# A change to a kernel

A Trainium2 kernel in Tile. Each change is traced through the code before it is run; then its result is given, and at the end why.

## The inputs

From the reference program:

~~~python
kernel_name = 'mk_conv_preact_d4_conv_nchw1024_54e504'
~~~

The reference program's inputs, by name, type and shape:

~~~text
x: float32 [1, 1024, 64, 64]
L0_conv_log_A: float32 [64]
L0_conv_dt_w: float32 [1, 64]
L0_conv_dt_b: float32 [1]
L0_conv_ln_w: float32 [64, 64]
L0_conv_ln_b: float32 [64, 64]
L1_conv_weight: float32 [1024, 1024]
L1_conv_bias: float32 [1024, 1]
L2_conv_in_proj_w: float32 [3072, 1024]
L2_conv_in_proj_b: float32 [3072]
L2_conv_dw_w: float32 [1024, 1, 3]
L2_conv_dw_b: float32 [1024]
L2_conv_dbc_w: float32 [34, 1024]
L2_conv_dbc_b: float32 [34]
L2_conv_A_log: float32 [2, 8]
L2_conv_Dparam: float32 [2]
L2_conv_mobius: float32 [2, 4]
L2_conv_out_proj_w: float32 [1024, 1024]
L2_conv_out_proj_b: float32 [1024]
L3_conv_weight: float32 [1024, 1024]
L3_conv_bias: float32 [1024, 1]
~~~

## The kernel

This version passes the check below. Parts that the changes do not touch are left out, as marked.

~~~python
from contextlib import ExitStack
import numpy as np
import concourse.bass as bass
import concourse.tile as tile
from concourse import mybir
from concourse._compat import with_exitstack
F32 = mybir.dt.float32
BF16 = mybir.dt.bfloat16
I32 = mybir.dt.int32
AF = mybir.ActivationFunctionType
ALU = mybir.AluOpType
AX = mybir.AxisListType
PSUM = bass.MemoryType.PSUM
DRAM = bass.MemoryType.DRAM
P = 128
C = 1024
HW = 64
N = HW * HW
CT = C // P
NB = 8
FB = N // NB
TPB = FB // P
NT = N // P
R = FB // HW
# ... lines 25 to 29 left out
LT = LC - S
NK = -(-N // LT)
# ... lines 32 to 36 left out
W1, WX, WR, WG, WO, W3 = range(6)
NW = 3
KH = CT // 2
OG = 2
NG = KH // OG
NP = NB // 2
QB = FB // 2
# ... lines 44 to 48 left out
HN = N // 2
T0 = HN // P
TR = HW // 2
TW = HW // T0
CH = 2
NPIECE = T0 // 4
_PAR = [("b1", CT), ("bin", OI), ("dww", 3 * CT), ("dwb", CT), ("bout", CT), ("b3", CT),
        ("logA", 2), ("lnw", NT), ("lnb", NT), ("dtw", T0), ("dtb", 1),
        ("Alog", S), ("D", 1), ("mob", 4 * HEADS), ("dbcb", HEADS * NF)]
_CST = [("ident", P), ("fold", LC), ("same", P), ("upto", LC), ("far", LC), ("eye", LC), ("eye8", S),
        ("spec", NF2), ("from", 1), ("to", NK), ("group", P), ("row", P),
        ("gx", NT), ("gy", NT), ("flip", 7)]
def _columns(spec):
    at, out = 0, {}
# ... lines 63 to 69 left out
def tile_net(ctx: ExitStack, tc: tile.TileContext, x, par_d, cst_d, w_d, w2_d, dbcw_d, out):
    nc = tc.nc
    const = ctx.enter_context(tc.tile_pool(name="const", bufs=1))
    psum = ctx.enter_context(tc.tile_pool(name="psum", bufs=2, space=PSUM))
    gemm = [None]
    def ps_tp(name):
        return psum.tile([P, FB], F32, tag="tp", name=name)
    dram = ctx.enter_context(tc.tile_pool(name="dram", bufs=1, space=DRAM))
    def ps_tile(tag, bufs, name):
        pool = psum if tag == "tp" else phase[0]
        return pool.tile([P, FB], F32, tag=tag, bufs=bufs, name=name)
    x0_d, x1_d, x2_d = (dram.tile([C, N], F32, name=f"x{i}_d") for i in range(3))
    s_d = [[[dram.tile([P, KH * OG * P], F32, name=f"s{m}_{g}_{i}_d") for i in range(4)]
            for g in range(NG)] for m in range(NW)]
    s2_d = {m: dram.tile([7, 7, P, 2 * QO], F32, name=f"s2_{m}_d") for m in (WG, WO, W3)}
    res_d = dram.tile([C, N], F32, name="res_d")
    tok_d = dram.tile([HEADS * N + NSPEC, DH + NF2], F32, name="tok_d")
    y_d = dram.tile([HEADS * N + P * NK, DH], F32, name="y_d")
# ... lines 88 to 93 left out
    def pcol(name, i, rows=P):
        at = PAR[name].start + i
        return par[:rows, at : at + 1]
    X = [None] * NB
    places = [2, 3, 0, 1]
    def load(nb, d):
        at = places.pop(0)
        places.append(at)
        X[nb] = image[:, :, at * FB : (at + 1) * FB]
        nc.sync.dma_start(X[nb], d[:, nb * FB : (nb + 1) * FB].rearrange("(ct p) n -> p ct n", p=P))
    def save(nb, d):
        nc.scalar.dma_start(d[:, nb * FB : (nb + 1) * FB].rearrange("(ct p) n -> p ct n", p=P), X[nb])
    small = ctx.enter_context(tc.tile_pool(name="small", bufs=2))
    images = ExitStack()
    xpool = images.enter_context(tc.tile_pool(name="xres", bufs=1))
    image = xpool.tile([P, CT, HN], F32, name="image")
    E_ = mybir.EngineType
    stats = const.tile([P, CT, NB, 6], F32, name="stats")
# ... lines 112 to 116 left out
    def finish_of(steps):
        while True:
            try:
                next(steps)
            except StopIteration as stop:
                return stop.value
    def rsqrt(v, n, name, rows=P):
        r = small.tile([P, CT], F32, tag="rs_r", name=f"{name}_r")[:rows, :n]
        t = small.tile([P, CT], F32, tag="rs_t", name=f"{name}_t")[:rows, :n]
# ... lines 126 to 132 left out
    def moments(name, ct0=0, n=CT):
        mv = small.tile([P, 2, CT], F32, tag="gn_mv", name=f"{name}_mv")
# ... lines 135 to 139 left out
    def norm_steps(name, mean, var, n=CT, layernorm=False):
        def tile_(what):
            return small.tile([P, CT], F32, tag=f"gn_{what}", name=f"{name}_{what}")[:, :n]
# ... lines 143 to 152 left out
        v, bias = tile_("v"), tile_("bias")
# ... lines 154 to 161 left out
        nc.vector.scalar_tensor_tensor(bias, centre, -1.0, scale, ALU.mult, ALU.mult)
        return scale, bias
    src = const.tile([P, NK], I32, name="src")
    dst_ = const.tile([P, NK], I32, name="dst")
    nc.vector.tensor_copy(src, cst[:, CST["from"]].to_broadcast([P, NK]))
    nc.vector.tensor_copy(dst_, cst[:, CST["to"]])
    diag = const.tile([P, LC], F32, name="diag")
    nc.vector.tensor_scalar(diag, cst[:, CST["eye"]], pcol("D", 0), None, ALU.mult)
    with tc.tile_pool(name="spec", bufs=1) as sp:
# ... lines 171 to 227 left out
    def sort_work():
        eng, bits = nc.vector, 7
        flip = cst[: HEADS * NT, CST["flip"]]
        def compare(t, new, bit):
# ... lines 232 to 234 left out
            rows, _, w = t.shape
# ... lines 236 to 256 left out
        def turn_over(t, new):
            rows, _, w = t.shape
# ... lines 259 to 263 left out
            nc.scalar.copy(new.rearrange("p c w -> p (c w)"), pt[:w, : 2 * rows])
# ... lines 265 to 294 left out
        for h in range(HEADS):
            r0, full = h * LC + S, (NK - 1) * LT
            perm = perm_d[h * N : (h + 1) * N]
            for idx in (src, dst_):
                nc.gpsimd.dma_start(idx[r0 : r0 + LT, : NK - 1],
                                  perm[:full].rearrange("(k r) o -> r (k o)", r=LT))
                nc.gpsimd.dma_start(idx[r0 : r0 + N - full, NK - 1 :], perm[full:])
    coming = [None]
    def sort_on(quiet, n=2):
        for _ in range(n):
            was = coming[0]
            if was is None or (was == "compare" and not quiet):
                return
            coming[0] = next(order, None)
            if "turn" in (was, coming[0]):
                return
    def pause(n, first=None):
        yield first
        for _ in range(n - 1):
            yield
    def sum_weights(m, pool, dma, parts=2, lag=(0, 0)):
        half = KH * OG * P // parts
        for g, at in ((g, slice(i * half, (i + 1) * half)) for g in range(NG) for i in range(parts)):
            def t(name, src=None):
                w = pool.tile([P, half], F32, tag=f"s_{name}", name=f"s{m}_{g}_{name}_{at.start}", bufs=1)
                if src is not None:
# ... lines 321 to 333 left out
    def sum_weights2(m, pool, dma, width=P, lag=(0, 0)):
# ... lines 335 to 337 left out
        for c in range(2 * QO // width):
            at = slice(c * width, (c + 1) * width)
            w = pool.tile([P, 7, 4, width], F32, tag="s2", name=f"s2_{m}_{c}", bufs=1)
# ... lines 341 to 359 left out
    mean0 = const.tile([P, CT], F32, name="mean0")
    sum0 = const.tile([P, CT, 2 * NPIECE], F32, name="sum0")
    sq0 = const.tile([P, CT, 2 * NPIECE], F32, name="sq0")
    with tc.issue_after(exp_ln.ins), tc.tile_pool(name="l0x", bufs=2) as lx, \
            tc.tile_pool(name="l0x2", bufs=1) as lx2, \
            tc.tile_pool(name="wsum0", bufs=1, side="right") as wsum0, \
            tc.tile_pool(name="l0", bufs=2) as l0, tc.tile_pool(name="ps0", bufs=2, space=PSUM) as ps0, \
            tc.manual_schedule(engines={E_.DVE, E_.Activation, E_.Pool, E_.PE, E_.SP}):
        NU, NI = CT // CH * 2, CT // CH * 2 * NPIECE
# ... lines 369 to 390 left out
        for t in range(T0):
            nc.gpsimd.tensor_scalar(dtm[:, t, :], cst[:, CST["row"]], pcol("dtw", t), None, ALU.mult)
# ... lines 393 to 395 left out
        nmean0 = l0.tile([P, CT], F32, name="nmean0", bufs=1)
        make_scores()
        def unit_stats(u, some):
            c, h = divmod(u, 2)
            for j in some:
                k, i = divmod(j, 4)
                nc.vector.bn_stats(stats[:, c * CH + k, 4 * h + i, :], half(u)[:, k, i * FB : (i + 1) * FB])
# ... lines 403 to 410 left out
        def normalize(n):
            u, j = divmod(n, 4)
            q, k = divmod(j, CH)
            scale, bias = norms[u // 2]
            xn[n] = l0.tile([P, 2, TR, HW // 4], F32, tag=f"xn{k}", name=f"xn{n}")
            part = half(u)[:, k, :].rearrange("p (r a g w) -> p a g r w", r=TR, a=2, g=2)[:, q]
            nc.scalar.activation(xn[n], part, AF.Identity, bias=bias[:, k : k + 1], scale=scale[:, k : k + 1])
# ... lines 418 to 420 left out
        def turn_in(i, share):
            u, g = divmod(i, NPIECE)
            XT[i] = l0.tile([P, 4, CH * P], F32, tag="xt", name=f"xt{i}", bufs=10)
            for b in range(2):
                pt = ps_tp(f"xpt{i}_{b}")
# ... lines 426 to 430 left out
                for j in range(2):
                    at = (u % 2) * T0 + 4 * g + 2 * b + j
                    to, ps = XT[i][:, 2 * b + j, :], pt[:, j * CH * P : (j + 1) * CH * P]
                    if 2 * b + j in share:
                        nc.vector.tensor_scalar(to, ps, pcol("lnw", at), pcol("lnb", at), ALU.mult, ALU.add)
                    else:
                        nc.scalar.activation(to, ps, AF.Identity, bias=pcol("lnb", at), scale=pcol("lnw", at))
        def row_dt(i):
            u, g = divmod(i, NPIECE)
            if g == 0:
                PD[u] = ps0.tile([P, FB], F32, tag="pd", name=f"pd{u}")
# ... lines 442 to 444 left out
        def decay(u, step):
            if step == 0:
# ... lines 447 to 450 left out
                nc.scalar.activation(e, v, AF.Abs, bias=pcol("dtb", 0))
                nc.scalar.activation(e, e, AF.Exp, scale=-1.0)
                nc.scalar.activation(m, v, AF.Relu, bias=pcol("dtb", 0))
                nc.scalar.activation(e, e, AF.Ln, bias=1.0)
# ... lines 455 to 457 left out
            else:
                A[u] = ps0.tile([P, FB], F32, tag="a", name=f"a{u}")
# ... lines 460 to 473 left out
        def turn_back(i):
            PB[i] = []
            for k in range(CH):
                pb = ps0.tile([P, 4, P], F32, tag="pb", name=f"pb{i}_{k}")
                for j in range(4):
                    nc.tensor.transpose(pb[:, j, :], XT[i][:, j, k * P : (k + 1) * P], ident)
                PB[i].append(pb)
        def add_up(i):
            u, g = divmod(i, NPIECE)
            c, h = divmod(u, 2)
            for k in range(CH):
                part = half(u)[:, k, :].rearrange("p (r g q j) -> p g r q j", r=TR, g=4, q=4)[:, g]
                at = h * NPIECE + g
                ps = PB[i][k].rearrange("p j (r q) -> p r q j", r=TR)
                nc.vector.scalar_tensor_tensor(part, ps, 1.0, part, ALU.mult, ALU.add,
                                               accum_out=sum0[:, c * CH + k, at : at + 1])
        def squares(u, j, g=None):
# ... lines 491 to 493 left out
            junk = l0.tile([P, HN // 2], BF16, tag="junk", name=f"junk{u}_{j}_{g}", bufs=1)
            if g is None:
                part, at = half(u)[:, k, q * HN // 2 : (q + 1) * HN // 2], h * NPIECE + q
            else:
                part = half(u)[:, k, :].rearrange("p (r w) -> p r w", r=TR)[:, :, 16 * g : 16 * g + 16]
                at = h * NPIECE + g
                junk = junk[:, :FB].rearrange("p (r w) -> p r w", r=TR)
            nc.scalar.activation(junk, part, AF.Square, bias=nmean0[:, ct : ct + 1], accum_out=sq0[:, ct, at : at + 1])
        sums = (None for m in (W1, WX) for _ in sum_weights(m, wsum0, nc.gpsimd, lag=(1, 0)))
# ... lines 503 to 534 left out
        chain = iter(())
        for i in range(NI):
# ... lines 537 to 566 left out
            next(chain, None)
# ... lines 568 to 576 left out
            next(sums, None)
        for _ in sums:
# ... lines 579 to 582 left out
        mean1 = const.tile([P, CT], F32, name="mean1")
        var1 = const.tile([P, CT], F32, name="var1")
        off = l0.tile([P, CT], F32, name="off", bufs=1)
# ... lines 586 to 591 left out
    for nb in range(NB // 2, NB):
        X[nb] = image[:, :, (nb - NB // 2) * FB : (nb - NB // 2 + 1) * FB]
    one_step = ExitStack()
    wpool = one_step.enter_context(tc.tile_pool(name="wts", bufs=5, reuse_waits="tile"))
    gemm.append(one_step.enter_context(tc.tile_pool(name="gemm", bufs=2, space=PSUM)))
    bpool = one_step.enter_context(tc.tile_pool(name="bsets", bufs=KH, reuse_waits="tile"))
    turn_ = [0]
    def b_tile(name, k, pair):
        return bpool.tile([P, FB], F32, tag=name, name=f"{name}_{pair}_{k}")
    def b_sets(B, make, first=False, eng=None):
        def plain(name, row, col):
            B[name] = []
            for k in range(KH):
                t = b_tile(name, k, B["name"])
                make(t, row * KH + k, col)
                B[name].append(t)
        def comb(name, one, two, ks, eng):
            if name not in B:
                B[name] = [b_tile(name, k, B["name"]) for k in range(KH)]
            for k in ks:
                eng.tensor_tensor(B[name][k], B[one][k], B[two][k], ALU.subtract)
        slow = nc.vector if first else eng or nc.gpsimd
        plain("b21", 1, 0)
        yield
        plain("b11", 0, 0)
        yield
        plain("b22", 1, 1)
        yield
        plain("t1", 0, 1)
        comb("t1", "t1", "b11", range(KH), nc.vector)
        yield
        comb("t2", "b22", "t1", range(KH), slow)
        yield
        for name, one, two in (("t3", "t2", "b11"), ("t4", "b21", "t2")):
            for ks in ((0, 1), (2, 3)):
                comb(name, one, two, ks, eng or nc.gpsimd)
                yield
    def weights(m, g, i):
        w = wpool.tile([P, KH, OG * P], F32, tag="w", name=f"w{m}_{g}_{i}")
        d = w_d[m, g, (0, 1, 3)[i]] if i < 3 else s_d[m][g][i - 3]
        with tc.issue_after(last_keep.ins):
            nc.sync.dma_start(w, d.rearrange("p (k o) -> p k o", k=KH))
        return w
    def multiply(m, B, put, add, fine=False):
        for g in range(NG):
            one, two = ("A", "B") if turn_[0] == 0 else ("B", "A")
            turn_[0] ^= 1
            def banks(tag, what):
                return [gemm[-1].tile([P, FB], F32, tag=tag, name=f"mm{what}_{m}_{B['name']}_{g}_{i}")
                        for i in range(OG)]
            def product(to, i, name, fresh):
                w = weights(m, g, i)
                for o in range(OG):
                    for k in range(KH):
                        nc.tensor.matmul(to[o], w[:, k, o * P : (o + 1) * P], B[name][k],
                                         start=(fresh and k == 0), stop=(k == KH - 1),
                                         skip_group_check=True)
                    if fine and o == 0:
                        yield True
            def out(fn, row, col, ps):
                for o in range(OG):
                    fn(row * KH + g * OG + o, col, ps[o])
            b = banks(two, 2)
            yield from product(b, 1, "b21", True)
            out(put, 0, 0, b)
            yield
            a = banks(one, 1)
            yield from product(a, 0, "b11", True)
            out(add, 0, 0, a)
            yield
            b = banks(two, 3)
            yield from product(b, 6, "b22", True)
            out(put, 0, 1, b)
            yield
            yield from product(a, 4, "t2", False)
            out(put, 1, 0, a)
            yield
            b = banks(two, 7)
            yield from product(b, 5, "t3", True)
            out(put, 1, 1, b)
            yield
            yield from product(a, 3, "t1", False)
            out(add, 0, 1, a)
            out(add, 1, 1, a)
            yield
# ... lines 677 to 683 stand in the diff
                if before is not None:
                    before(pairs[i])
# ... lines 686 to 694 stand in the diff
            left = 7 * NG * len(mats)
            for m in mats:
                for half in multiply(m, B, lambda o, c, ps: put(m, o, 2 * pair + c, ps),
                                     lambda o, c, ps: add(m, o, 2 * pair + c, ps), fine):
                    if half:
                        yield True
                        continue
                    if tell:
                        yield False
                    left -= 1
                    next(steps if left < 5 else late, None)
# ... lines 706 to 712 stand in the diff
            sc, bi = scale[:, ct : ct + 1], bias[:, ct : ct + 1]
            nc.scalar.activation(t, X[nb][:, ct, :], AF.Identity, bias=bi, scale=sc)
        return make
    def pointwise(name, m, bias_name, order, src, dst):
        norm = finish_of(norm_steps(f"gn{name}", mean1, var1))
        def before(pair):
            for nb in (2 * pair, 2 * pair + 1):
                if X[nb] is None:
                    load(nb, src)
        def put(m, o, nb, ps):
            part = X[nb][:, o, :]
            nc.vector.scalar_tensor_tensor(part, ps, pcol(bias_name, o), part, ALU.add, ALU.add)
        def add(m, o, nb, ps):
            part = X[nb][:, o, :]
            nc.vector.tensor_tensor(part, ps, part, ALU.add)
            take_stats(nb, o)
        def after(pair):
            for nb in (2 * pair, 2 * pair + 1):
                save(nb, dst)
        yield from run(order, [m], normed(norm), put, add, before, after)
    sum_pool = tc.tile_pool(name="sums", bufs=1, side="right")
    sum1 = sum_pool.__enter__()
    def forget(pairs):
        for pair in pairs:
            X[2 * pair] = X[2 * pair + 1] = None
    EARLY, LATE = [0, 1], [2, 3]
    forget(EARLY)
    order = sort_work()
    coming[0] = next(order)
    sums = (busy for f in (sum_weights(WR, sum1, nc.scalar, lag=(1, 1)),
                               sum_weights2(WG, sum1, nc.scalar, lag=(1, 1))) for busy in f)
    with tc.manual_schedule(engines={E_.DVE, E_.PE, E_.Pool, E_.Activation}):
        for i, _ in enumerate(pointwise("l1", W1, "b1", [3, 2] + EARLY, x0_d, x1_d)):
            busy = next(sums, None) if i % 14 < 13 else None
            sort_on(not busy and 3 < i % 14 < 13)
        for _ in sums:
            pass
    sum_pool.__exit__(None, None, None)
    norm2 = group_norm("gn2")
    def before2(pair):
# ... lines 753 to 758 stand in the diff
        both = pa.tile([P, CT, NV], F32, name="both", bufs=1)
        row = pa2.tile([P, 2 * TPB + 1, HEADS, NF2], F32, name="row", bufs=1)
        carry = pa.tile([P, CT, 2], F32, name="carry", bufs=1)
        end = pa.tile([P, CT], F32, name="end", bufs=1)
        xs, done, accs = {}, {}, {}
        dbcb = par[:, PAR["dbcb"]]
        def tok_rows(t0, q, n, c0, h):
            return tok_d[h * N + t0 : h * N + t0 + q * P, c0 : c0 + n].rearrange("(q p) c -> p q c", p=P)
        def conv(o, nb):
            side = nb % 2
            xo = xs[o]
            n = f"{o}_{nb}"
            cv = psa.tile([P, FB], F32, tag="cv", name=f"cvp{n}", bufs=2)
            if side == 1:
                nc.vector.tensor_copy(carry[:, o, :], xo[:, 2 * FB :])
            at = side * FB
            nc.scalar.activation(cv, xo[:, at : at + FB], AF.Identity, bias=pcol("dwb", o),
                                 scale=pcol("dww", 3 * o))
            for t in (1, 2):
                nc.vector.scalar_tensor_tensor(cv, xo[:, at + t : at + t + FB], pcol("dww", 3 * o + t), cv,
                                               ALU.mult, ALU.add)
            if nb == NB - 1:
                e = end[:, o : o + 1]
                nc.vector.tensor_scalar(e, xo[:, 2 * FB : 2 * FB + 1], pcol("dww", 3 * o), pcol("dwb", o),
                                        ALU.mult, ALU.add)
                nc.vector.scalar_tensor_tensor(e, xo[:, 2 * FB + 1 :], pcol("dww", 3 * o + 1), e,
                                               ALU.mult, ALU.add)
            return o, nb, cv
        def turn(o, nb, cv):
            pair, side = divmod(nb, 2)
            h, c0 = o // KH, (o % KH) * P
            t0 = nb * FB - 1
            n = f"{o}_{nb}"
            xt = pa.tile([P, TPB, NV], F32, tag="xt", name=f"l2xt{n}", bufs=3)
            for q0 in (0, 2):
                pt = ps_tp(f"l2pt{n}_{q0}")[:, : 2 * NV]
                for q in range(2):
                    nc.tensor.matmul(pt[:, q * NV : (q + 1) * NV], cv[:, (q0 + q) * P : (q0 + q + 1) * P],
                                     both[:, o, :], start=True, stop=True)
                nc.scalar.copy(xt[:, q0 : q0 + 2, :].rearrange("p q c -> p (q c)"), pt)
            if pair not in accs:
                accs[pair] = pa.tile([P, 2 * TPB + 1, HEADS * NF], F32, tag="acc", name=f"acc{pair}", bufs=2)
            acc = accs[pair][:, side * TPB : (side + 1) * TPB, :]
            old = acc if nb in done else dbcb.unsqueeze(1).to_broadcast([P, TPB, HEADS * NF])
            done[nb] = True
            nc.gpsimd.tensor_tensor(acc, xt[:, :, P:], old, ALU.add)
            xt = xt[:, :, :P]
            if nb == 0:
                nc.sync.dma_start(tok_d[h * N : h * N + P - 1, c0 : c0 + P], xt[1:, 0, :])
                nc.sync.dma_start(tok_rows(t0 + P, TPB - 1, P, c0, h), xt[:, 1:, :])
            else:
                nc.sync.dma_start(tok_rows(t0, TPB, P, c0, h), xt)
        def put2a(m, o, nb, ps):
            pair, side = divmod(nb, 2)
            if side == 0:
                xs[o] = pa.tile([P, 2 + 2 * FB], F32, tag="xs", name=f"xs{o}_{pair}", bufs=4)
                if pair == 0:
                    nc.vector.memset(xs[o][:, :2], 0.0)
                else:
                    nc.vector.tensor_copy(xs[o][:, :2], carry[:, o, :])
            nc.scalar.copy(xs[o][:, 2 + side * FB : 2 + (side + 1) * FB], ps)
        CONVS = 2
        have, ready, due, due2, due3 = set(), [], [], [], []
        def add2a(m, o, nb, ps):
            pair, side = divmod(nb, 2)
            part = xs[o][:, 2 + side * FB : 2 + (side + 1) * FB]
            nc.vector.tensor_tensor(part, ps, part, ALU.add)
            nc.scalar.activation(part, part, AF.Silu, bias=pcol("bin", o))
            have.add((o, nb))
            if side == 0:
                ready.append((o, nb))
                if (o, nb + 1) in have:
                    ready.append((o, nb + 1))
            elif (o, nb - 1) in have:
                ready.append((o, nb))
        def follow():
# ... lines 835 to 838 left out
            due2[:] = []
            for o, nb, ps in made:
                cv = pa.tile([P, FB], F32, tag="cv", name=f"cv{o}_{nb}", bufs=4)
                nc.scalar.activation(cv, ps, AF.Silu)
                due2.append((o, nb, cv))
            due[:] = ready[:CONVS]
            del ready[:CONVS]
        def finish(pair):
            n = 2 * TPB
            yield
            acc = accs[pair].rearrange("p b (h f) -> p b h f", h=HEADS)
            if pair == NP - 1:
                nc.vector.memset(acc[:, n], 0.0)
                nc.scalar.activation(end, end, AF.Silu)
                pe = ps_tp("end_pt")
                nc.tensor.transpose(pe[:CT, :P], end, ident)
                et = pa.tile([CT, P], F32, name="end_t", bufs=1)
                nc.scalar.copy(et, pe[:CT, :P])
                for h in range(HEADS):
                    nc.sync.dma_start(tok_d[h * N + N - 1 : h * N + N, :DH].rearrange("a (b c) -> (a b) c", c=P),
                                      et[h * KH : (h + 1) * KH, :])
                pz = ps_tp("end_dbc")
                for o in range(CT):
                    nc.tensor.matmul(pz[:1, : HEADS * NF], end[:, o : o + 1], both[:, o, P:], start=(o == 0), stop=(o == CT - 1))
                nc.vector.tensor_tensor(accs[pair][:1, n], pz[:1, : HEADS * NF], dbcb[:1], ALU.add)
                n += 1
            def t(name):
                w = pa.tile([P, 2 * TPB + 1, HEADS], F32, tag=f"sp_{name}", name=f"sp_{name}{pair}", bufs=1)
                return w[:, :n]
            f = acc[:, :n]
            v, m, e, u, d = t("v"), t("m"), t("e"), t("u"), t("d")
            nc.vector.tensor_copy(v, f[:, :, :, 0])
            nc.vector.tensor_scalar(m, v, 0.0, None, ALU.max)
            nc.scalar.activation(e, v, AF.Abs)
            nc.scalar.activation(e, e, AF.Exp, scale=-1.0)
            nc.vector.tensor_scalar(u, e, 1.0, None, ALU.add)
            nc.vector.tensor_scalar(d, u, -1.0, None, ALU.add)
            nc.vector.tensor_tensor(d, e, d, ALU.subtract)
            nc.vector.reciprocal(v, u)
            nc.vector.tensor_tensor(d, d, v, ALU.mult)
            nc.scalar.activation(u, u, AF.Ln)
            nc.vector.tensor_tensor(u, u, d, ALU.add)
            nc.vector.tensor_tensor(u, u, m, ALU.add)
            nc.vector.tensor_copy(row[:, :n, :, HS], u)
            t0 = pair * 2 * FB - 1
            for h in range(HEADS):
                nc.vector.tensor_tensor(row[:, :n, h, h * S : (h + 1) * S], f[:, :, h, 1 : 1 + S],
                                        u[:, :, h].unsqueeze(2).to_broadcast([P, n, S]), ALU.mult)
                c0 = (2 * HEADS + h) * S
                nc.vector.tensor_copy(row[:, :n, h, c0 : c0 + S], f[:, :, h, 1 + S :])
                if pair == 0:
                    nc.sync.dma_start(tok_d[h * N : h * N + P - 1, DH:], row[1:, 0, h, :])
                    nc.sync.dma_start(tok_rows(t0 + P, 2 * TPB - 1, NF2, DH, h), row[:, 1 : 2 * TPB, h, :])
                else:
                    nc.sync.dma_start(tok_rows(t0, 2 * TPB, NF2, DH, h), row[:, : 2 * TPB, h, :])
                if n > 2 * TPB:
                    nc.sync.dma_start(tok_d[h * N + N - 1 : h * N + N, DH:], row[:1, 2 * TPB, h, :])
        forget(LATE)
        with tc.manual_schedule(engines={E_.DVE, E_.PE, E_.Pool, E_.Activation}):
            nc.sync.dma_start(both[:, :, P:], dbcw_d)
            nc.gpsimd.tensor_copy(both[:, :, :P], ident.unsqueeze(1).to_broadcast([P, CT, P]))
            nc.gpsimd.memset(row, 0.0)
            ends, i = iter(()), -1
            for half in run(EARLY + LATE, [WX], normed(norm2), put2a, add2a, before2,
                            last_eng=nc.vector, fine=True, tell=True):
                if half:
                    if due3:
                        turn(*due3.pop(0))
                elif half is False:
                    follow()
                if half is not None:
                    continue
                i += 1
                if i > 14 and i % 14 == 4:
                    ends = finish(i // 14 - 1)
                next(ends, None)
# ... lines 915 to 926 stand in the diff
        for g in (*G2, *B2[0], *B2[1]):
# ... lines 928 to 947 stand in the diff
            nc.gpsimd.indirect_dma_start(
                out=g[:, :], out_offset=None, in_=tok_d[:, :],
                in_offset=bass.IndirectOffsetOnAxis(ap=src[:, k : k + 1], axis=0),
            )
        def step_sums(k):
            steps_[k] = ds = pb.tile([P, LC], F32, tag="ds", name=f"ds{k}")
            nc.scalar.activation(ds, cst[:, CST["upto"]], AF.Identity, scale=rows[k][:, DH + HS : DH + HS + 1])
        def turn_rows(k):
            pr = ps_tp(f"pr{k}")
            R, BC, D = pr[:, :LC], pr[:BW, LC : LC + P + LC], pr[:, 2 * LC + P : 3 * LC + P]
            nc.tensor.matmul(BC, rows[k][:, DH + NF2 - BW :], turn, start=True, stop=True)
            nc.tensor.matmul(R, cst[:, CST["same"]], steps_.pop(k), start=True, stop=True)
            return R, BC, D
        def spread_decay(k, R, BC, D):
            bts, cd = B2[k % 2]
            cts = pb.tile([HS, LC], F32, tag="cts", name=f"cts{k}")
            nc.vector.tensor_copy(cts, BC[64 + 2 * HS : 64 + 3 * HS, P:])
            nc.vector.tensor_copy(bts[:HS], BC[64 : 64 + HS, :P])
            nc.gpsimd.tensor_tensor(cd[:HS], cts.unsqueeze(1).to_broadcast([HS, S, LC]),
                                    eye8.unsqueeze(2).to_broadcast([HS, S, LC]), ALU.mult)
            cj = pb.tile([P, 1], F32, tag="cj", name=f"cj{k}")
            nc.vector.scalar_tensor_tensor(D, R, 1.0, cst[:, CST["eye"]], ALU.mult, ALU.mult,
                                           accum_out=cj)
            nc.vector.scalar_tensor_tensor(D, R, cj, cst[:, CST["far"]], ALU.subtract, ALU.max)
            E = decay_[k] = pb.tile([P, S, LC], F32, tag="E", name=f"E{k}")
            nc.vector.tensor_tensor(E, D.unsqueeze(1).to_broadcast([P, S, LC]),
                                    negA.unsqueeze(2).to_broadcast([P, S, LC]), ALU.mult)
        def cross(k):
            bts, cd = B2[k % 2]
            pg = psb.tile([P, FB], F32, tag="g", name=f"pg{k}")
            nc.tensor.matmul(pg, bts, cd.rearrange("p s t -> p (s t)"), start=True, stop=True)
            return pg
        def weigh(k, pg):
            E = decay_.pop(k)
            Ef = E.rearrange("p s t -> p (s t)")
            nc.vector.tensor_tensor(Ef, Ef, pg, ALU.mult)
            K = pg[:, :LC]
            nc.vector.tensor_reduce(K, E.rearrange("p s t -> p t s"), AX.X, ALU.add)
            for h in range(HEADS):
                at = slice(h * LC, (h + 1) * LC)
                nc.vector.tensor_tensor(G2[k % 2][at, at], K[at], diag[at], ALU.add)
        def apply(k):
            py = psb.tile([P, FB], F32, tag="y", name=f"py{k}")
            nc.tensor.matmul(py, G2[k % 2], rows.pop(k)[:, :DH], start=True, stop=True)
            if k + 1 < NK:
                for h in range(HEADS):
                    nc.scalar.copy(rows[k + 1][h * LC : h * LC + S, :DH], py[h * LC : h * LC + S])
            y = pb.tile([P, DH], F32, tag="y", name=f"y{k}")
            nc.scalar.copy(y, py)
            return y
        def scatter(k, y):
            nc.gpsimd.indirect_dma_start(
# ... lines 1000 to 1018 stand in the diff
            for k in range(-1, NK + 1):
                upto = first + (k + 2) * (total - first) // (NK + 2)
                turned = turn_rows(k + 1) if k + 1 < NK else None
                if k > 0:
                    weigh(k - 1, pgs.pop(k - 1))
                if turned is not None:
                    spread_decay(k + 1, *turned)
                if k + 2 < NK:
                    step_sums(k + 2)
                next_units(upto)
                y = apply(k - 1) if k > 0 else None
                if 0 <= k < NK:
                    pgs[k] = cross(k)
                if k + 1 < NK:
                    nc.scalar.activation(decay_[k + 1], decay_[k + 1], AF.Exp)
                if y is not None:
                    scatter(k - 1, y)
                if 3 < k + 4 < NK:
# ... lines 1037 to 1043 stand in the diff
            next(units, None)
            while silus:
# ... lines 1046 to 1051 stand in the diff
    xq = ctx.enter_context(tc.tile_pool(name="xq", bufs=4, reuse_waits="tile"))
    bq = ctx.enter_context(tc.tile_pool(name="bq", bufs=13, reuse_waits="tile"))
    tq = ctx.enter_context(tc.tile_pool(name="tq", bufs=2, reuse_waits="tile"))
    yq = ctx.enter_context(tc.tile_pool(name="yq", bufs=2, reuse_waits="tile"))
    pq = ctx.enter_context(tc.tile_pool(name="pq", bufs=2, space=PSUM))
    JOB, HALVES = 49, {"C": (0, 0), "Q": (1, 1), "V": (1, 0)}
    def two_steps(jobs, norm, src_d):
        at = {}
        held = {}
        inner = {}
        bank = {}
        def then(slot, f):
            at.setdefault(slot, []).append(f)
        def tile_of(j, name):
            if (j, name) not in held:
                held[j, name] = bq.tile([P, KH, FB], F32, tag="b", name=f"q{name}_{jobs[j][1]}_{jobs[j][2]}")
            return held[j, name]
        def piece(t, row, col):
            return t[:, 2 * row : 2 * row + 2, col * QB : (col + 1) * QB]
        def rows_of(d, row, nb, k0=0, n=KH):
            r0 = (row * KH + k0) * P
            return d[r0 : r0 + n * P, nb * FB : (nb + 1) * FB].rearrange("(k p) n -> p k n", p=P)
        def fetch(d, pair, row, col, key):
            held[key] = t = xq.tile([P, KH, FB], F32, tag="x", name="x" + "_".join(map(str, key)))
            nc.scalar.dma_start(t, rows_of(d, row, 2 * pair + col))
        def less(eng, to, a, b):
            eng.tensor_tensor(to, a, b, ALU.subtract)
        def fill(j, name, row, col, k):
            ct = row * KH + k
            nc.scalar.activation(tile_of(j, name)[:, k], held[j, "x", name][:, k], AF.Identity,
                                 bias=norm[1][:, ct : ct + 1], scale=norm[0][:, ct : ct + 1])
        def comb(j, to, a, b, k):
            less(nc.vector, tile_of(j, to)[:, k], tile_of(j, a)[:, k], tile_of(j, b)[:, k])
        def inner_sum(j, name, i):
            if i == 0:
                for r in range(2):
                    for c in range(2):
                        inner[j, name, f"b{r + 1}{c + 1}"] = piece(tile_of(j, name), r, c)
            t = f"t{i + 1}"
            inner[j, name, t] = tq.tile([P, 2, QB], F32, tag=t, name=f"{t}_{name}_{jobs[j][1]}_{jobs[j][2]}")
            a, b = (("b12", "b11"), ("b22", "t1"), ("t2", "b11"), ("b21", "t2"))[i]
            less(nc.gpsimd, inner[j, name, t], inner[j, name, a], inner[j, name, b])
        def gate(j, name, row, col, k, step):
            m, pair = jobs[j][1:]
            c = tile_of(j, name)
            if step == 0:
                nc.scalar.activation(c[:, k], c[:, k], AF.Silu, bias=pcol("bin", (m - WX) * CT + row * KH + k))
                nc.scalar.activation(c[:, k], c[:, k], AF.Silu)
            elif step == 1:
                pt = ps_tp(f"ypt{pair}_{name}{k}")
                for q in range(TPB):
                    nc.tensor.transpose(pt[:, q * P : (q + 1) * P],
                                        held[j, "y", name][:, q, k * P : (k + 1) * P], ident)
                nc.vector.tensor_tensor(c[:, k], c[:, k], pt, ALU.mult)
            else:
                nc.gpsimd.dma_start(c[:, k : k + 2], rows_of(res_d, row, 2 * pair + col, k, 2), accum_op=ALU.add)
        def load_y(j, name, row, col):
            held[j, "y", name] = t = yq.tile([P, TPB, DH], F32, tag="y", name=f"yq{jobs[j][2]}_{name}")
            nb = 2 * jobs[j][2] + col
            nc.scalar.dma_start(t, y_d[row * N + nb * FB : row * N + (nb + 1) * FB, :].rearrange(
                "(q p) c -> p q c", p=P))
        def quarter_stats(t, row, nb, k):
            nc.vector.bn_stats(stats[:, row * KH + k, nb, :], t[:, k])
        def plan(j):
            kind, m, pair = jobs[j]
            s0 = j * JOB
            final = j == len(jobs) - 1
            order = ORDER_B if kind == "out" else ORDER_A
            def on(slot, f, *a):
                then(s0 + slot, lambda: f(*a))
            if kind != "out":
                for name, row, col, slot, when in (("b11", 0, 0, -25, -14), ("b12", 0, 1, -14, -3),
                                                   ("b21", 1, 0, -10, -1), ("b22", 1, 1, 1, 8)):
                    on(slot, fetch, src_d, pair, row, col, (j, "x", name))
                    for k in range(KH):
                        on(when + k, fill, j, name, row, col, k)
                late = [(1, "t1", "b12", "b11"), (9, "t2", "b22", "t1"), (13, "t3", "t2", "b11"), (27, "t4", "b21", "t2")]
# ... lines 1129 to 1180 left out
            for name, row, col, when in done:
                nb = 2 * pair + col
                if quick:
                    first = {"C": 8, "Q": 30, "V": 37, "Z": 48}[name] if kind == "last" else min(when.values()) - 12
                    on(first, fetch, src_d, pair, row, col, (j, "x", name))
                for k, slot in when.items():
                    o = row * KH + k
                    def one(name=name, nb=nb, row=row, k=k, o=o):
                        c = tile_of(j, name)[:, k]
                        if kind == "last":
                            x = held[j, "x", name][:, k]
                            nc.vector.scalar_tensor_tensor(c, c, pcol("b3", o), x, ALU.add, ALU.add)
                            return
                        nc.scalar.activation(c, c, AF.Silu, bias=pcol("bout", o))
# ... lines 1195 to 1198 left out
                    if kind == "last":
                        on(slot + (0 if final else 2), lambda name=name, nb=nb, k=k, o=o: (
                            nc.sync if final else nc.scalar).dma_start(
                                out[o * P : (o + 1) * P, nb * FB : (nb + 1) * FB], tile_of(j, name)[:, k]))
# ... lines 1203 to 1217 left out
        def emit(j, outer, kind, row, col, ps):
# ... lines 1219 to 1221 left out
            if outer in fresh:
                to = piece(tile_of(j, fresh[outer]), row, col)
                if kind == "put":
                    nc.scalar.copy(to, ps)
                else:
                    nc.vector.tensor_tensor(to, ps, to, ALU.add)
            elif kind == "put" and outer in ("P2", "P7"):
                to = piece(tile_of(j, "C" if outer == "P2" else "V"), row, col)
                nc.vector.tensor_tensor(to, ps, piece(tile_of(j, "Z"), row, col), ALU.add)
            else:
                to = piece(tile_of(j, {"P2": "C", "P6": "Z", "P7": "V", "P4": "V", "P3": "Z"}[outer]), row, col)
                nc.vector.tensor_tensor(to, ps, to, ALU.add)
        def product(j, outer, name):
            _, m, pair = jobs[j]
            (a, block), (b, operand) = SIDES[outer], SIDES[name]
            w = wq.tile([P, 2, QO], F32, tag="w", name=f"wq{m}_{pair}_{outer}{name}")
# ... lines 1238 to 1245 left out
            if new:
                bank[j, outer, tag] = pq.tile([P, OG, QB], F32, tag=tag, name=f"q{m}_{pair}_{outer}{name}")
            ps = bank[j, outer, tag]
            for o in range(OG):
                for k in range(2):
                    nc.tensor.matmul(ps[:, o, :], w[:, k, o * P : (o + 1) * P], rhs[:, k, :],
                                     start=(new and o == 0 and k == 0), stop=(k == 1), skip_group_check=True)
            for kind, row, col in {"P1": [("put", 0, 0)], "P2": [("add", 0, 0)], "P6": [("put", 1, 0)],
                                   "P7": [("put", 1, 1)], "P5": [("put", 0, 1), ("add", 1, 1)],
                                   "P4": [("add", 1, 0)], "P3": [("add", 0, 1)]}[name]:
                emit(j, outer, kind, row, col, ps)
# ... lines 1257 to 1259 left out
        for slot in range(min(at), max(max(at), end + 6) + 1):
# ... lines 1261 to 1269 left out
    with tc.manual_schedule(engines={E_.DVE, E_.PE, E_.Pool, E_.Activation}):
        two_steps([job for pair in range(NP) for job in (("gate", WG, pair), ("out", WO, pair))], norm2, x1_d)
    norm3 = group_norm("gn3")
    with tc.manual_schedule(engines={E_.DVE, E_.PE, E_.Pool, E_.Activation}):
        two_steps([("last", W3, pair) for pair in range(NP)], norm3, x2_d)
# ... lines 1275 to 1282 left out
def _constants():
# ... lines 1284 to 1290 left out
    c[:, CST["upto"]] = (t < S) | (r <= t)
# ... lines 1292 to 1298 left out
    c[:, CST["to"]] = HEADS * N + np.arange(NK)[None, :] * P + p
# ... lines 1300 to 1309 left out
def kernel(**inputs):
# ... lines 1311 to 1319 left out
    par[:, PAR["bin"]] = cols(g["L2_conv_in_proj_b"])
    par[:, PAR["dww"]] = g["L2_conv_dw_w"].reshape(CT, P, 3).transpose(1, 0, 2).reshape(P, 3 * CT)
# ... lines 1322 to 1335 left out
    def halves(w):
        v = w.reshape(2, NG, OG * P, 2, KH, P)
        return v.transpose(1, 0, 3, 5, 4, 2).reshape(NG, 4, P, KH * OG * P)
# ... lines 1339 to 1341 left out
    arrays = {
# ... lines 1343 to 1348 left out
        "dbcw": g["L2_conv_dbc_w"].T.reshape(CT, P, HEADS * NF).transpose(1, 0, 2),
# ... lines 1350 to 1358 left out
~~~

## The check

Each version is built for the chip and then run in the instruction-level simulator with its race detector on. The run must end, and the outputs must be finite and agree with the reference within bounds. A version can fail by a data race, a semaphore race, a deadlock, NaN or inf, wrong values, a read of memory that it has not written, or a refusal by the build. The simulator fills memory that was never written with NaN and refuses most reads of bytes that still belong to an earlier tile. Tile gives a tile its slot at its first write; tiles of one tag take their slots in the order in which the code first writes them, while other ready work may be reordered; a deadlock over slots is found when the kernel is built.

## Change 1, to the kernel above

~~~diff
--- before.py
+++ after.py
@@ -677,7 +677,8 @@
             yield from product(b, 2, "t4", False)
             out(add, 1, 0, b)
             yield
-    def run(pairs, mats, make, put, add, before=None, after=None, last_eng=None, fine=False, tell=False):
+    last_B = [None]
+    def run(pairs, mats, make, put, add, before=None, after=None, last_eng=None, fine=False, tell=False, B=None):
         def sets(i):
             B = {"name": f"{mats[0]}_{pairs[i]}"}
             def steps():
@@ -686,9 +687,12 @@
                 yield from b_sets(B, lambda t, ct, col: make(t, ct, 2 * pairs[i] + col), first=(i == 0),
                                   eng=last_eng if i == len(pairs) - 1 else None)
             return B, steps()
-        B, steps = sets(0)
-        for _ in range(5):
-            next(steps)
+        if B is None:
+            B, steps = sets(0)
+            for _ in range(5):
+                next(steps)
+        else:
+            steps = iter(())
         for i, pair in enumerate(pairs):
             late = steps
             nxt, steps = sets(i + 1) if i + 1 < len(pairs) else (None, iter(()))
@@ -706,7 +710,7 @@
                     yield
             if after is not None:
                 after(pair)
-            B = nxt
+            last_B[0], B = B, nxt
     def normed(norm):
         scale, bias = norm
         def make(t, ct, nb, eng=[0]):
@@ -753,6 +757,22 @@
         for nb in (2 * pair, 2 * pair + 1):
             if X[nb] is None:
                 load(nb, x1_d)
+    rg_pool = tc.tile_pool(name="l2r", bufs=2)
+    rg_pools = [rg_pool.__enter__()]
+    part, silus = {}, []
+    def put2b(m, o, nb, ps):
+        part[o, nb] = rg_pools[-1].tile([P, FB], F32, tag="rg", name=f"rg{o}_{nb}")
+        nc.scalar.copy(part[o, nb], ps)
+    def add2b(m, o, nb, ps):
+        r = part.pop((o, nb))
+        nc.vector.tensor_tensor(r, ps, r, ALU.add)
+        silus.append((o, nb, r))
+    def activate(n):
+        for o, nb, r in silus[:n]:
+            nc.scalar.activation(r, r, AF.Silu, bias=pcol("bin", CT + o))
+        for o, nb, r in silus[:n]:
+            nc.sync.dma_start(res_d[o * P : (o + 1) * P, nb * FB : (nb + 1) * FB], r)
+        del silus[:n]
     with tc.tile_pool(name="l2a", bufs=2) as pa, tc.tile_pool(name="l2a2", bufs=1) as pa2, \
             tc.tile_pool(name="ps2a", bufs=1, space=PSUM) as psa:
         NV = P + HEADS * NF
@@ -915,12 +935,24 @@
                 sort_on(3 < i % 14 < 13 or i > 44)
             while coming[0] is not None:
                 sort_on(True)
+            forget(EARLY)
+            units = run([3, 2] + EARLY, [WR], normed(norm2), put2b, add2b, before2, fine=True, B=last_B[0])
+            total, first, given = NP * 2 * NG * 7, 11, 0
+            def next_units(upto):
+                nonlocal given
+                if given < upto:
+                    given += 1
+                    next(units, None)
             while ready or due or due2 or due3:
                 follow()
+                for _ in range(2):
+                    next_units(6)
+                activate(len(silus))
             for _ in finish(NP - 1):
                 pass
-    with tc.tile_pool(name="l2r", bufs=9) as prg, tc.tile_pool(name="l2g", bufs=5) as pgat, tc.tile_pool(name="l2b", bufs=2) as pb, tc.tile_pool(name="l2h", bufs=1) as ph, \
+    with tc.tile_pool(name="l2r2", bufs=8) as prg, tc.tile_pool(name="l2g", bufs=5) as pgat, tc.tile_pool(name="l2b", bufs=2) as pb, tc.tile_pool(name="l2h", bufs=1) as ph, \
             tc.tile_pool(name="ps2b", bufs=1, space=PSUM) as psb:
+        rg_pools.append(prg)
         G2 = [ph.tile([P, P], F32, name=f"G{i}") for i in range(2)]
         B2 = [(ph.tile([MW, P], F32, name=f"bts{i}"), ph.tile([MW, S, LC], F32, name=f"cd{i}"))
               for i in range(2)]
@@ -928,20 +960,6 @@
             nc.gpsimd.memset(g, 0.0)
         eye8 = cst[: HEADS * S, CST["eye8"]]
         turn = cst[:, CST["ident"].start : CST["fold"].stop]
-        part, silus = {}, []
-        def put2b(m, o, nb, ps):
-            part[o, nb] = prg.tile([P, FB], F32, tag="rg", name=f"rg{o}_{nb}")
-            nc.scalar.copy(part[o, nb], ps)
-        def add2b(m, o, nb, ps):
-            r = part.pop((o, nb))
-            nc.vector.tensor_tensor(r, ps, r, ALU.add)
-            silus.append((o, nb, r))
-        def activate(n):
-            for o, nb, r in silus[:n]:
-                nc.scalar.activation(r, r, AF.Silu, bias=pcol("bin", CT + o))
-            for o, nb, r in silus[:n]:
-                nc.sync.dma_start(res_d[o * P : (o + 1) * P, nb * FB : (nb + 1) * FB], r)
-            del silus[:n]
         rows, decay_, steps_ = {}, {}, {}
         def gather(k):
             rows[k] = g = pgat.tile([P, DH + NF2], F32, tag="g", name=f"g{k}")
@@ -1000,19 +1018,11 @@
                 out=y_d[:, :], out_offset=bass.IndirectOffsetOnAxis(ap=dst_[:, k : k + 1], axis=0),
                 in_=y[:, :], in_offset=None,
             )
-        forget(EARLY)
-        units = run(LATE + EARLY, [WR], normed(norm2), put2b, add2b, before2, fine=True)
-        total, first, given = NP * 2 * NG * 7, 11, 0
         sums = (None for m in (WO, W3) for _ in sum_weights2(m, ph, nc.sync, 64))
-        def next_units(upto):
-            nonlocal given
-            if given < upto:
-                given += 1
-                next(units, None)
         pgs = {}
         with tc.manual_schedule(engines={E_.DVE, E_.PE, E_.Pool, E_.Activation}):
             while given < first:
-                next_units(first)
+                next_units(total)
             for k in range(4):
                 gather(k)
             step_sums(0)
@@ -1037,7 +1047,7 @@
                     gather(k + 4)
                 next_units(upto)
                 next(sums, None)
-                if len(silus) > 4 or k > NK - 4:
+                if len(silus) > 3:
                     activate(4)
             while given < total:
                 next_units(total)
@@ -1046,6 +1056,7 @@
                 activate(4)
             for _ in sums:
                 pass
+    rg_pool.__exit__(None, None, None)
     one_step.close()
     images.close()
     wq = ctx.enter_context(tc.tile_pool(name="wq", bufs=10, reuse_waits="tile"))
~~~

### Trace

**Step 1. The diff by hunk.**
- Hunk 1: `run` gains a parameter `B`; a holder `last_B` appears.
- Hunk 2: with `B` given, no first set is built and `steps` is empty.
- Hunk 3: at each pair's end, `last_B[0], B = B, nxt`.
- Hunk 4: SBUF pool `l2r` (bufs 2) is opened before `l2a`; `put2b`, `add2b` and `activate` move up and allocate tag `rg` from `rg_pools[-1]`.
- Hunk 5: the WR generator `units` is created in `l2a` with order [3, 2, 0, 1] and `B=last_B[0]`; up to 6 half products run inside the tail loop. The second pool becomes `l2r2`, bufs 8.
- Hunks 6 and 7: old definitions go; the loop up to `first` calls `next_units(total)`.
- Hunk 8: the activation condition becomes `len(silus) > 3`.
- Hunk 9: `rg_pool` exits before `one_step.close()`.

**Step 2. Is the handed-over B the right, complete set?** The WX loop exhausts its generator over `EARLY + LATE` = [0, 1, 2, 3], so `last_B[0]` is set for pair 3 before `units` is created. In each pair `left` falls from 14. The five calls with `left < 5` run b21, b11, b22, t1 and t2 of the next set; the nine `late` calls run the two t3 and two t4 steps. Set 3 therefore holds all seven names. WX and WR both use `normed(norm2)`, so the values match WR's first pair, now 3.

**Step 3. Are the slots of set 3 still its own?** `bpool` has KH = 4 slots per tag, all held by set 3. The next writer of those tags is `sets(1)` of WR (pair 2), traced when `left` reaches 4, after ten products. By then both groups have used b21, b11 and b22. The remaining t2, t3, t1 and t4 uses follow the same interleaving as between pairs inside one run. For t2 of the new set, the fifth call comes after product 14; t1 is rebuilt on the fourth, after product 13. The second group runs b21, b11, b22, t2, t3, t1, t4 as products 8 to 14, so t1's last use is product 13. Each rewrite is traced after the last read, and Tile adds the wait.

**Step 4. Does the new order break the image places?** Before WX, pair 0 sits in places 2,3 and pair 1 in 0,1. WX loads pair 2 into 2,3 and pair 3 into 0,1. The question is whether WR's load of pair 0 into 2,3 destroys pair 2, which now comes second. `forget(EARLY)` leaves X[4..7] set, so pair 2 is not reloaded. Its plain sets are made at the end of pair 3. The load of pair 0 is `before` in `sets(2)`, called at the end of pair 2, after all those reads. Pair 1 then goes to 0,1, where pair 3 is finished with. The data are right, and the load waits for traced readers.

**Step 5. The first trips.** `fine=True` gives two yields per product, 28 per pair, 112 in all, equal to `total`. Trip 1 of the tail loop: b21, two `rg` tiles by `put2b`. Trip 2: b11, `add2b`, then `activate(2)` emits Silu and the store. Trip 3: b22, two new tiles for (0,1). They need the two slots of `l2r`; the Silu and store that free them are traced earlier on ScalarE and SP. With fewer trips, fewer tiles are taken. The head of `follow` is left out, so the exact trip count is unseen; two or four halves also work.

**Step 6. Can eight slots of `l2r2` deadlock?** `put2b` writes through `nc.scalar.copy`, and Silu is on the same manually ordered ScalarE, so a slot must have its Silu traced before the put that reuses it.
- Up to given = 11: put(1,0) and put(1,1) take 4 slots in `l2r2`. With only two halves done earlier, put(0,1) falls there too, making 6.
- Product t1 adds (0,1) and (1,1): four silus, two possibly from `l2r`. `> 3` activates them at the end of that k.
- t4 leaves two silus. The next group's put(0,0) makes 4 live, its add makes four silus.
- A trip of k has at most two halves, so after that add at most one half of b22 runs before the check; its put comes later. Then (0,1), (1,0), (1,1) reach 6 live.
The peak is 6 in steady state, and at most 8 if an early pair of silus lingers. The slots suffice.

**Step 7. The last trips.** NK = ceil(4096/56) = 74 if LT is 56, as HEADS·LC = 128 and S = 8 suggest. `upto` at k = NK is 11 + 101 = 112, about 1.33 halves per k against two calls. The dropped `k > NK - 4` clause only moves stores into `while silus:`, which drains them all. `next(units, None)` then ends the generator.

**Step 8. Names and legality.** `part`, `silus`, `given` are locals of `tile_net` set before use, so `nonlocal given` holds. ScalarE and VectorE read PSUM banks and write SBUF, which the Trainium skill's PSUM page allows. PSUM pools are unchanged: gemm A and B at two each, tp two, plus `psa` or `psb`. `turn_` carries across runs, so new banks come from the normal rotation.

**Step 9. Pool nesting and space.** `l2r` opens after `bsets` and closes after `l2r2`, before `one_step`: last in, first out. `l2a` grows by 4 KiB, the later phase by 2 KiB (18 to 20). Image 64, weights 20, sets 56, roughly 44 KiB of `l2a` tiles and the 4 KiB of `l2r`, plus some 10 of constants, come near 198 KiB of about 208, per the skill's SBUF page. Left-out tiles keep an exact total out of reach.

**Step 10. PSUM order and DRAM.** WR products enter PE's fixed order between `turn` matmuls, in their own banks; each group starts with `start=True`. WR stores go to `res_d`, which the printed part of the scan phase neither reads nor writes otherwise. `tok_d` gathers still come after `finish(NP - 1)`.

**Step 11. Weighing.** No fault was found. The riskiest new access is WR's read of WX's pair-3 set together with the reordered image. It is closed by `last_B[0], B = B, nxt` after exhaustion and by `before` running after pair 2's plain sets. The remaining doubt is space and unseen lines. The forecast is a pass.

Verdict before the run: it passes the check (chance of passing: 82 in 100).

### Result

The version passed the check.

## Why change 1 passed

A near version deadlocked:

~~~text
DeadlockException: Deadlock detected!
Tile rg4_7_6647 (needed by I-6648, InstTensorCopy from kernel.py::766) is waiting for a slot of tag 'rg' of pool 'l2r' (bufs=4); all of that tag's slots are held by rg0_7_6518, rg1_7_6520, rg4_6_6554, rg5_6_6556.
Tile s2_4_1_6899 (needed by I-6900, InstDMACopy from kernel.py::342) is waiting for a slot of tag 's2' of pool 'l2h' (bufs=1); all of that tag's slots are held by s2_4_0_6710.
Tile w2_1_5_7041 (needed by I-7042, InstDMACopy from kernel.py::633) is waiting for a slot of tag 'w' of pool 'wts' (bufs=5); all of that tag's slots are held by w2_0_2_6665, w2_1_0_6825, w2_1_1_6739, w2_1_4_6976, w2_1_6_6877.
[cut]
~~~

From that version to this one:

~~~diff
--- before.py
+++ after.py
@@ -758,9 +758,8 @@
             if X[nb] is None:
                 load(nb, x1_d)
-    rg_pool = tc.tile_pool(name="l2r", bufs=4)
+    rg_pool = tc.tile_pool(name="l2r", bufs=2)
     rg_pools = [rg_pool.__enter__()]
     part, silus = {}, []
     def put2b(m, o, nb, ps):
-        rg_pools.append(rg_pools.pop(0))
         part[o, nb] = rg_pools[-1].tile([P, FB], F32, tag="rg", name=f"rg{o}_{nb}")
         nc.scalar.copy(part[o, nb], ps)
@@ -939,5 +938,5 @@
             forget(EARLY)
             units = run([3, 2] + EARLY, [WR], normed(norm2), put2b, add2b, before2, fine=True, B=last_B[0])
-            total, first, given = NP * 2 * NG * 7, 13, 0
+            total, first, given = NP * 2 * NG * 7, 11, 0
             def next_units(upto):
                 nonlocal given
@@ -948,9 +947,9 @@
                 follow()
                 for _ in range(2):
-                    next_units(total)
+                    next_units(6)
                 activate(len(silus))
             for _ in finish(NP - 1):
                 pass
-    with tc.tile_pool(name="l2r2", bufs=5) as prg, tc.tile_pool(name="l2g", bufs=5) as pgat, tc.tile_pool(name="l2b", bufs=2) as pb, tc.tile_pool(name="l2h", bufs=1) as ph, \
+    with tc.tile_pool(name="l2r2", bufs=8) as prg, tc.tile_pool(name="l2g", bufs=5) as pgat, tc.tile_pool(name="l2b", bufs=2) as pb, tc.tile_pool(name="l2h", bufs=1) as ph, \
             tc.tile_pool(name="ps2b", bufs=1, space=PSUM) as psb:
         rg_pools.append(prg)
@@ -1049,5 +1048,5 @@
                 next_units(upto)
                 next(sums, None)
-                if len(silus) > 4 or k > NK - 4:
+                if len(silus) > 3:
                     activate(4)
             while given < total:
~~~

The place most likely to break is the `rg` slot supply. In a column group, b22 writes rg0_7 and rg1_7, t2 writes rg4_6 and rg5_6, t3 writes rg4_7 and rg5_7. Only the later t1 product adds into nb 7 and only t4 into rg4_6 and rg5_6. Six unfinished tiles must therefore be live before any can reach its Silu and store.

This version caps the tail at three products with `next_units(6)`. Within `l2r`, rg0_6 and rg1_6 are activated before rg0_7 and rg1_7 need its two slots. After `rg_pools.append(prg)`, `rg_pools[-1]` is always `l2r2`, whose eight slots cover the peak of six.

The near version ran `next_units(total)` and rotated with `rg_pools.append(rg_pools.pop(0))`. Its message shows all four `l2r` slots held by rg0_7, rg1_7, rg4_6 and rg5_6 while I-6648, the ScalarE copy for rg4_7, waits. The Silus that would free them stand behind that copy in the manual ScalarE order. The message does not say whether the copy was still in the tail or was the first put after the second pool opened; there the rotation picks `l2r` again.

The deciding rule, from message and code: a slot's release must not lie behind the write that waits for it.

On a chip. No chip run of this version is shown, and a pass in the simulator leaves that open.

The trace in hindsight. The forecast was right. Step 6 decided it, by counting six live tiles against eight slots, with step 5 showing that two slots of `l2r` serve the three capped products. Step 6's "at most 8" is a loose bound; the recount gives six.

Step 5 left the tail's trip count open. The near message puts both rg4_6 and rg5_6 in `l2r`, which needs at least four trips, so the cap of six halves is reached here. Step 7's NK of 74 and step 9's total of about 198 KiB rested on left-out lines; the result settles that the build fits, not the exact total.

To carry over. When products are moved earlier into a phase with a small pool, list the tiles put but not yet finished at each stopping point, and check that the pool named at each put has that many slots without relying on a release later in the same engine's fixed order.
